# A change to a kernel

A Trainium2 kernel in raw Bass. Each change is traced through the code before it is run; then its result is given, and at the end why.

## The inputs

From the reference program:

~~~python
kernel_name = 'mk_adaln_d2_jaxref_r8_4d150e'
~~~

The reference program's inputs, by name, type and shape:

~~~text
L0_attn_x: float32 [4, 1024, 128]
L0_attn_qkv_w: float32 [384, 128]
L0_attn_out_w: float32 [128, 128]
L0_attn_out_b: float32 [128]
L0_ffn_router_w: float32 [8, 128]
L0_ffn_expert_w1: float32 [8, 512, 128]
L0_ffn_expert_b1: float32 [8, 512]
L0_ffn_expert_w2: float32 [8, 128, 512]
L0_ffn_expert_b2: float32 [8, 128]
L0_c: float32 [4, 128]
L0_wmod: float32 [128, 768]
L1_attn_in_proj_w: float32 [384, 128]
L1_attn_in_proj_b: float32 [384]
L1_attn_out_proj_w: float32 [128, 128]
L1_attn_out_proj_b: float32 [128]
L1_attn_Qp_w: float32 [64, 128]
L1_attn_Qp_b: float32 [64]
L1_attn_Kp_w: float32 [64, 128]
L1_attn_Kp_b: float32 [64]
L1_attn_Vp_w: float32 [128, 128]
L1_attn_Vp_b: float32 [128]
L1_attn_lam: float32 []
L1_attn_ff1_w: float32 [512, 128]
L1_attn_ff1_b: float32 [512]
L1_attn_ff2_w: float32 [128, 512]
L1_attn_ff2_b: float32 [128]
L1_attn_ln1_g: float32 [128]
L1_attn_ln1_b: float32 [128]
L1_attn_ln2_g: float32 [128]
L1_attn_ln2_b: float32 [128]
L1_ffn_Wr: float32 [128, 8]
L1_ffn_W1: float32 [8, 128, 512]
L1_ffn_b1: float32 [8, 512]
L1_ffn_W2: float32 [8, 512, 128]
L1_ffn_b2: float32 [8, 128]
L1_c: float32 [4, 128]
L1_wmod: float32 [128, 768]
~~~

## The kernel

This version passes the check below. Parts that the changes do not touch are left out, as marked.

~~~python
from contextlib import ExitStack
import numpy as np
import concourse.bass as bass
from concourse import mybir
ALU = mybir.AluOpType
ACT = mybir.ActivationFunctionType
AX = mybir.AxisListType
F32 = mybir.dt.float32
BF16 = mybir.dt.bfloat16
F16 = mybir.dt.float16
F32R = mybir.dt.float32r
I32 = mybir.dt.int32
P = 128
B, T, C = 4, 1024, 128
# ... lines 15 to 37 left out
CAPACITY = int(T / E * 1.25)
SA, CA, GA, SB, CB, GB = range(6)
class Alloc:
# ... lines 41 to 47 left out
    def sem(self, name):
        self.sems.append(self.ctx.enter_context(self.nc.semaphore(name + self.tag)))
        return self.sems[-1]
    def sem_ranges(self):
# ... lines 52 to 54 left out
        return [range(first, last + 1) for first, last in zip(firsts, lasts)]
class Steps:
    def __init__(self, eng, sem):
        self.eng, self.sem, self.n = eng, sem, 0
# ... lines 59 to 68 left out
BATCH_TILES = (2 * T // P + E - 1, E * CAPACITY // P)
# ... lines 70 to 72 left out
UNROLL = 4
QUARTERS = 4
class ExpertRows:
    def __init__(self, nc, layer):
        self.tiles = BATCH_TILES[layer]
        self.trash = B * self.tiles * P
        self.cleared = self.trash + (2 * UNROLL * P if layer == 0 else 0)
        self.total = self.cleared if layer == 0 else B * E * T + TRASH_AT * (T - CAPACITY)
        self.width = C if layer == 0 else ROW1
        self.rows = nc.dram_tensor(f"expert_rows{layer}_dram", [self.total, self.width], F32, kind="Internal").ap()
# ... lines 83 to 89 left out
class Moe:
    def __init__(self, a, rows):
        self.tiles, self.slots = rows.tiles, rows.tiles * P
        self.rows = rows.rows
        self.h = a.sb("expert_input", [P, TILES, C])
        self.tile_expert = a.sb("tile_expert", [P, B * self.tiles + UNROLL], I32)
# ... lines 96 to 103 left out
        at = b * NT + i % QUARTERS * (NT // QUARTERS)
# ... lines 105 to 109 left out
    def send_rows(self, g, pool, b, part=0, parts=1, apart=None):
        rows = [(k, n) for k in range(2) for n in range(NT)]
        each = len(rows) // parts
        for k, n in rows[part * each : part * each + each]:
            pool.indirect_dma_start(
                self.rows, bass.IndirectOffsetOnAxis(ap=g.pick0[:, b, k, n : n + 1], axis=0), self.h[:, b * NT + n, :], None
# ... lines 116 to 166 left out
        at = self.free.pop(0)
# ... lines 168 to 222 left out
def front(nc, g, moe, up_nat, down_nat, expert_rows, dram):
# ... lines 224 to 226 left out
    with ExitStack() as ctx:
# ... lines 228 to 236 left out
        mod0 = moe.mod0
# ... lines 238 to 279 left out
        tile_no = a.sb("tile_no", [P, moe.tiles])
        begun = a.sb("begun", [P, 2, moe.tiles, E])
        expert = a.sb("expert", [P, 2 * moe.tiles])
# ... lines 283 to 295 left out
        rows_loaded = a.sem("rows_loaded")
# ... lines 297 to 372 left out
        with nc.Block() as block:
            @block.sync
            def _(sp):
# ... lines 376 to 407 left out
                for dst, src in g.small_loads(dram) + moe.loads(dram):
                    sp.dma_start(dst, src).then_inc(rows_loaded, 16)
# ... lines 410 to 414 left out
                sp.wait_ge(rows_loaded, 16 * len(g.small_loads(dram) + moe.loads(dram)))
# ... lines 416 to 418 left out
            def _(pool):
                step = Steps(pool, pool_vec)
                def first_consts():
# ... lines 422 to 438 left out
                    pool.sem_inc(consts_ready, 1)
                def more_consts():
# ... lines 441 to 449 left out
                    for b in range(B):
                        step(pool.memset(first_row[:, b, :], float(b * moe.slots)))
                    step(pool.memset(moe.tile_expert[:, B * moe.tiles :], 0))
                    step(pool.iota(tile_no[:], pattern=[[1, moe.tiles]], base=0, channel_multiplier=0, allow_small_or_imprecise_dtypes=True))
# ... lines 454 to 460 left out
                    pool.sem_inc(consts_ready, 1)
# ... lines 462 to 468 left out
                def normal(b):
# ... lines 470 to 472 left out
                    for n in range(b * NT, b * NT + NT):
                        ins = pool.tensor_scalar(moe.h[:, n, :], g.x[:, n, :], ln_a.rstd[:, n : n + 1], ln_a.center[:, n : n + 1], ALU.mult, ALU.add)
# ... lines 475 to 517 left out
                def scale_and_shift(b):
# ... lines 519 to 521 left out
                    moe.scale_and_shift(pool, step, b)
                def scale_and_shift_part(b, i):
# ... lines 524 to 526 left out
                    moe.scale_and_shift_part(pool, step, b, i)
                def send(b, q):
# ... lines 529 to 532 left out
                    moe.send_rows(g, pool, b, q, SEND_PARTS)
# ... lines 534 to 551 left out
            def _(dve):
# ... lines 553 to 566 left out
                def keep_columns():
# ... lines 568 to 572 left out
                    dve.sem_inc(small_free[small.at("col")], 1)
# ... lines 574 to 706 left out
                def experts_of_tiles(p):
                    of_pair = [P, 2, moe.tiles, E]
# ... lines 709 to 713 left out
                    step(dve.tensor_scalar(moe.tile_expert[:, 2 * p * moe.tiles : (2 * p + 2) * moe.tiles], expert[:], -1.0, None, ALU.add))
# ... lines 715 to 780 left out
            def _(act):
# ... lines 782 to 784 left out
                def exp_lam():
                    act.wait_ge(rows_loaded, 16 * len(g.small_loads(dram) + moe.loads(dram)))
# ... lines 787 to 793 left out
                def normal(b):
# ... lines 795 to 797 left out
                    for n in range(b * NT, b * NT + NT):
                        ins = act.activation(moe.h[:, n, :], g.x[:, n, :], ACT.Identity, scale=ln_a.rstd[:, n : n + 1], bias=ln_a.center[:, n : n + 1])
# ... lines 800 to 849 left out
                def normal2(b, h):
# ... lines 851 to 853 left out
                    for n in range(b * NT + h * H, b * NT + h * H + H):
                        ins = act.activation(moe.h[:, n, :], g.x[:, n, :], ACT.Identity, scale=ln_b.rstd[:, n : n + 1], bias=ln_b.center[:, n : n + 1])
# ... lines 856 to 902 left out
            def _(pe):
# ... lines 904 to 909 left out
                def done(ins, *key):
                    ins.then_inc(made_big if is_big(*key) else made_small, 1)
                def turn_cond():
                    pe.wait_ge(ident_ready, 1)
                    pe.wait_ge(cond_loaded, 32)
                    done(pe.transpose(take("ct")[:, 0 : 2 * B], cond[:], g.ident[0 : 2 * B, 0 : 2 * B]), "ct")
                def columns():
# ... lines 917 to 921 left out
                    done(ins, "col")
                def mod_rows(b):
                    pe.wait_ge(silu_ready, 1)
                    pe.wait_ge(first_loaded, 64)
                    done(pe.matmul(take("row", b)[:], silu_b[:, b, :], wmod[:, 0, GA * C : 6 * C], start=True, stop=True), "row", b)
                def fold_queries():
                    pe.wait_ge(first_loaded, 64)
                    done(pe.matmul(take("fm")[:, 0:P], nat0[:, 0, :], nat0[:, 1, :], start=True, stop=True), "fm")
                def turn_out():
                    pe.wait_ge(ident_ready, 1)
                    pe.wait_ge(first_loaded, 64)
                    done(pe.transpose(take("wo")[:, 0:P], nat0[:, 3, :], g.ident[:]), "wo")
                def fold_values():
                    wait_kept(pe, "wo")
                    done(pe.matmul(take("fn")[:, 0:P], nat0[:, 2, :], out_t[:], start=True, stop=True), "fn")
                def turn(b, h):
                    wait_normal(pe, b)
                    to = take("tu", b, h)
                    for n in range(H):
                        ins = pe.transpose(to[:, n * P : n * P + P], moe.h[:, b * NT + h * H + n, :], g.ident[:])
                    done(ins, "tu", b, h)
                def queries(b, h):
                    wait_kept(pe, "tu", b, h)
                    wait_kept(pe, "fm")
                    done(pe.matmul(take("g", b, h)[:], fold_qk[:], h_t[:, b % 2, half(h)], start=True, stop=True), "g", b, h)
                def values(b, h):
# ... lines 948 to 953 left out
                    done(ins, "v", b, h)
                def score(b, i):
# ... lines 956 to 962 left out
                    done(pe.matmul(to[:, n - P : n], g.ident[:], g.causal[:], start=False, stop=True), "sc", b, i)
                def turn_probs(b, i, h):
# ... lines 965 to 970 left out
                    done(ins, "pt", b, i, h)
                def attend_row(b, i):
# ... lines 973 to 978 left out
                    done(ins, "pv", b, i)
                def turn2(b, h):
                    pe.wait_ge(xn2_ready, nth("no2", b, h))
                    to = take("tu2", b, h)
                    for n in range(H):
                        ins = pe.transpose(to[:, n * P : n * P + P], moe.h[:, b * NT + h * H + n, :], g.ident[:])
                    done(ins, "tu2", b, h)
                def logits(b, h):
# ... lines 987 to 992 left out
                    done(ins, "lg", b, h)
                def positions(p):
# ... lines 995 to 1010 left out
                    done(ins, "po", p)
                def turn_weights(j):
# ... lines 1013 to 1020 left out
                    done(ins, "wt", j)
                def mods1(i):
# ... lines 1023 to 1025 left out
                    done(
# ... lines 1027 to 1051 left out
def gather(pool, g, picked, b, parts, sem, apart=None):
    for k, n in parts:
        pool.indirect_dma_start(
            picked[k][:, b * NT + n, :], None, g.expert_rows0, bass.IndirectOffsetOnAxis(ap=g.pick0[:, b, k, n : n + 1], axis=0)
# ... lines 1056 to 1058 left out
def experts0(nc, g, moe, picked):
    STEPS = B * moe.tiles // UNROLL
    AHEAD = -(-moe.tiles // UNROLL)
    HALF = UNROLL // 2
    STATS_AT = (16, 20)
    ADDED_FIRST = 8
    with ExitStack() as ctx:
        a = Alloc(nc, ctx, "_experts0")
        x_rows = a.sb("x_rows", [P, UNROLL, C])
        x_t = a.sb("x_t", [C, UNROLL, P])
        up_now = a.sb("up_weights_now", [C, UNROLL, FC, P])
        pre = a.sb("pre", [P, 2, FC, P])
        hidden = a.sb("hidden", [P, 2, FC, P])
        y_rows = a.sb("y_rows", [P, UNROLL, C])
        unread = a.sb("unread", [P, 512])
        filled = a.sem("filled")
        xt_ps = a.ps("xt_ps", [C, UNROLL, P])
        up_ps = [a.ps(f"up_ps{i}", [P, FC, P]) for i in range(2)]
        down_ps = [a.ps(f"down_ps{i}", [P, 512]) for i in range(2)]
        rows_loaded = a.sem("rows_loaded")
        x_turned = a.sem("x_turned")
        x_t_ready = a.sem("x_t_ready")
        up_here = a.sem("up_weights_here")
        up_made = a.sem("up_made")
        pre_ready = a.sem("pre_ready")
# ... lines 1084 to 1090 stand in the diff
        sum_vec = a.sem("sum_vec")
        stats_vec = a.sem("stats_vec")
        summed = a.sem("summed")
        var_ready = a.sem("var_ready")
        rstd_ready = a.sem("rstd_ready")
        up_w = lambda e: g.wt0[:, bass.ds(e * FC + W_UP0, FC), :]
        up_bias = lambda e: g.weights(W_BIAS)[:, bass.ds(e * FC + B_UP0, FC)]
        down_w = lambda e, k: g.wt0[:, bass.ds(e * FC + (W_DOWN0 + k), 1), :].rearrange("p k c -> p (k c)")
        def experts_of(engine, tile, n):
            at = slice(tile, tile + n) if isinstance(tile, int) else bass.ds(tile, n)
            return nc.values_load_multi_w_load_instructions(
                moe.tile_expert[0:1, at],
                engines=(engine,),
                min_val=0,
                max_val=E - 1,
                skip_runtime_bounds_check_because="the router counts the experts that begin at a tile: the first always, all E at most",
            )[1]
        with nc.Block() as block:
            @block.sync
            def _(sp):
# ... lines 1111 to 1126 stand in the diff
                            sp.wait_ge(rows_here, i * UNROLL + 3 * UNROLL)
# ... lines 1128 to 1134 stand in the diff
                fills = [0]
                def fill():
                    fills[0] += 1
                    pool.memset(unread[:], 0.0).then_inc(filled, 1)
                    pool.wait_ge(filled, fills[0])
                for b in range(B):
                    if b >= SENT_EARLY:
                        step.settle()
                        for i in range(SEND_PARTS):
                            moe.send_rows(g, pool, b, i, SEND_PARTS, apart=fill)
                            if b + 1 < B and i < 2 * QUARTERS:
                                moe.scale_and_shift_part(pool, step, b + 1, i)
                    pool.wait_ge(g.rows_sent[b], 16 * 2 * NT)
                    pool.sem_inc(rows_here, moe.tiles)
                pool.sem_inc(rows_here, max(moe.tiles, 2 * UNROLL))
                sums = [weighted_sum(g, picked, b, NT // 2) for b in range(EARLY)]
                def add_up(b):
                    sums[b].pop(0)(pool, step)
                    if not sums[b]:
                        pool.sem_inc(summed, 1)
                def fetch(b, sem, of, behind):
                    for i, (n, k) in enumerate([(n, k) for k in range(2) for n in range(NT)]):
                        gather(pool, g, picked, b, [(k, n)], sem)
                        if i not in behind:
                            fill()
                        else:
# ... lines 1161 to 1174 stand in the diff
                    g.ln1.invert(pool, b).then_inc(rstd_ready, 1)
                pool.wait_ge(g.rows_picked, 2 * (16 * 2 * NT))
                pool.wait_ge(rstd_ready, EARLY)
            @block.vector
            def _(dve):
                def bring_up(e, k):
                    dve.tensor_copy(up_now[:, k % UNROLL], up_w(e)).then_inc(up_here, 1)
                def add_bias(e, tile, k):
                    dve.wait_ge(up_made, tile + 1)
                    dve.tensor_tensor(
                        pre[:, k % 2], up_ps[k % 2][:], up_bias(e).unsqueeze(2).to_broadcast([P, FC, P]), ALU.add
                    ).then_inc(pre_ready, 1)
                def add_down_bias(e, i, tile, k):
                    if k % HALF == 0:
                        dve.wait_ge(y_free, i * 2 + (k // HALF + 1))
                    dve.wait_ge(down_made, tile + 1)
                    dve.tensor_tensor(
                        y_rows[:, k, :], down_ps[k % 2][:, 0:C], moe.b2[:, bass.ds(e, 1), :].rearrange("p e c -> p (e c)"), ALU.add
                    ).then_inc(y_ready, 1)
                dve.sem_inc(y_ready, 2)
                e = experts_of(mybir.EngineType.DVE, 0, UNROLL)
                for k in range(UNROLL):
# ... lines 1197 to 1208 stand in the diff
                done = 0
                for b in range(EARLY):
                    parts = [lambda part=part: part(dve, step) for part in g.ln1.variance(g, b)]
                    def begin(b=b, part=parts[0]):
                        dve.wait_ge(summed, b + 1)
                        part()
                    def last(b=b, part=parts[-1]):
                        part()
                        g.ln1.variance_and_eps(dve, b).then_inc(var_ready, 1)
                    parts = [begin] + parts[1:-1] + [last]
                    with dve.Fori(done, STATS_AT[b]) as i:
                        tiles_of(i, [])
                    done = STATS_AT[b]
# ... lines 1222 to 1229 stand in the diff
                    act.wait_ge(x_turned, i + 1)
                    act.activation(x_t[:], xt_ps[:], ACT.Copy).then_inc(x_t_ready, 1)
                def gelu(tile, k):
                    act.wait_ge(pre_ready, tile + 1)
                    if k >= 2:
                        act.wait_ge(down_made, tile - 1)
                    act.activation(hidden[:, k % 2], pre[:, k % 2], ACT.Gelu).then_inc(hidden_ready, 1)
# ... lines 1237 to 1247 stand in the diff
                    for k in range(UNROLL):
                        ins = pe.transpose(xt_ps[:, k, :], x_rows[:, k, :], g.ident[:])
                    ins.then_inc(x_turned, 1)
                def go_up(tile, k):
                    pe.wait_ge(up_here, tile + 1)
                    for c in range(FC):
                        ins = pe.matmul(up_ps[k % 2][:, c, :], up_now[:, k % UNROLL, c, :], x_t[:, k % UNROLL, :], start=True, stop=True)
                    ins.then_inc(up_made, 1)
                def go_down(e, tile, k):
                    pe.wait_ge(y_ready, tile + 1)
                    for c in range(FC):
                        ins = pe.matmul(down_ps[k % 2][:, 0:C], hidden[:, k % 2, c, :], down_w(e, c), start=(c == 0), stop=(c == FC - 1))
                    ins.then_inc(down_made, 1)
                pe.wait_ge(rows_loaded, 16)
                turn_x()
# ... lines 1263 to 1280 stand in the diff
    def __init__(self, a):
        self.x = a.sb("x", [P, TILES, C])
        self.ident = a.sb("ident", [P, P])
        self.causal = a.sb("causal", [P, P])
        self.minus_half = a.sb("minus_half", [P, 16])
        self.mods = [None, a.sb("mod1", [P, B, 6 * C])]
        self.wt1 = a.sb("weights1_t", [P, W_SLOTS - W_SLOTS_L0, P])
        self.rows = a.sb("bias_rows", [P, len(ROWS), C])
        self.lam = a.sb("lam", [P, 1])
        self.v_bias = a.sb("v_bias", [P, C])
        self.expert_rank = a.sb("expert_rank", [P, E])
        self.before = a.sb("before", [P, P], BF16)
        self.ones_b = a.sb("ones_bf16", [P, P], BF16)
        self.rows_sent = [a.sem(f"rows0_sent{b}") for b in range(B)]
# ... lines 1295 to 1300 stand in the diff
        self.gates0 = a.sb("gates0", [P, B, 2, NT])
        self.pick0 = a.sb("pick0", [P, B, 2, NT], I32)
        self.ln1 = Norm1(a, "ln1", self.minus_half)
    def bias(self, row):
        return self.weights(W_BIAS)[:, row : row + 1]
    def weights(self, slot, n=None):
        w, at = (self.wt0, slot) if slot < W_SLOTS_L0 else (self.wt1, slot - W_SLOTS_L0)
        return w[:, at, :] if n is None else w[:, at : at + n, :]
    def row(self, name):
        return self.rows[:, ROWS.index(name), :]
    def mod_row(self, layer, b, part):
        return self.mods[layer][:, bass.ds(b, 1), part * C : part * C + C].to_broadcast([P, NT, C])
    def small_loads(self, dram):
        return [(self.rows[:, i, :], dram[n].partition_broadcast(P)) for i, n in enumerate(ROWS) if n != "L0_attn_out_b"] + [
            (self.wr1[:], dram["L1_ffn_Wr"]),
            (self.lam[:], dram["L1_attn_lam"].partition_broadcast(P)),
            (self.v_bias[:], dram["L1_attn_in_proj_b"][2 * C : 3 * C].partition_broadcast(P)),
        ]
HEADS, DH = 16, 8
GROUPS = HEADS // 4
PIECES = 2
HIGH_BITS = -(1 << 12)
ONE_BITS = 127 << 23
# ... lines 1324 to 1339 left out
class Fused:
# ... lines 1341 to 1363 left out
        at = slice(group * 32, group * 32 + 32)
# ... lines 1365 to 1375 left out
    def pads(self, eng, pack, value, ready, done):
        for c in range(2):
            rows = slice(c * HALF_ROWS + SHIFT_ROW, c * HALF_ROWS + HALF_ROWS)
            eng.memset(pack[rows].bitcast(I32), value).then_inc(ready, 1)
            eng.wait_ge(ready, done + c + 1)
# ... lines 1381 to 1445 left out
        at = slice(b * NT, b * NT + NT)
        return dve.tensor_scalar(self.var_eps[:, at], self.mean_var[:, at, 1], LN_EPS, None, ALU.add)
    def invert(self, pool, b):
        at = slice(b * NT, b * NT + NT)
        return pool.tensor_tensor(self.rstd[:, at], self.var_eps[:, at], self.minus_half[:, 0:NT], ALU.pow)
    def centers(self, dve, b):
        at = slice(b * NT, b * NT + NT)
# ... lines 1453 to 1476 left out
def combine_and_project(nc, g, f, scratch):
    nth, ring = Nth(PREP_ORDER), prep_ring()
    with ExitStack() as ctx:
# ... lines 1480 to 1523 left out
        sq_stored = f.sq_stored
        root_ready = a.sem("root_ready")
        shift_made = a.sem("shift_made")
        shift_ready = a.sem("shift_ready")
        shift_stored = f.shift_stored
        picked = (f.v, f.sparse_v)
        rows = lambda b: slice(b * NT, b * NT + NT)
        wide = lambda ap: ap.rearrange("p n c -> p (n c)")
        tiled = lambda ap: ap.rearrange("p (n c) -> p n c", c=C)
        def slot_of(*key):
            return ps[ring.at(*key)]
        def wait_made(eng, *key):
            eng.wait_ge(made, ring.number(*key))
        def wait_kept(eng, *key):
            eng.wait_ge(free[ring.at(*key)], ring.emptied_with(*key))
        def wait_normal(eng, b):
            by_dve = b in NORMS_ON_DVE
            before = [c for c in range(B) if (c in NORMS_ON_DVE) == by_dve and nth("norm", c) <= nth("norm", b)]
            eng.wait_ge(xn_ready[by_dve], len(before))
        def keep(ins, *key):
            ins.then_inc(free[ring.at(*key)], 1)
        with nc.Block() as block:
            @block.gpsimd
# ... lines 1547 to 1552 stand in the diff
                def rstds(b):
                    pool.wait_ge(var_ready, nth("stats", b))
                    ln.invert(pool, b).then_inc(rstd_ready, 1)
                def source(b):
                    wait_normal(pool, b)
                    if b == B - 2:
                        pool.wait_ge(center_ready, nth("center", b + 1))
                    after(pool, src_stored, 16 * b)
                    step(pool.tensor_tensor(src[:], xn[:, b % 2], g.mod_row(1, b, CA), ALU.mult))
                    step.settle()
                    pool.tensor_tensor(src[:], src[:], g.mod_row(1, b, SA), ALU.add).then_inc(src_ready, 1)
                def pads():
                    pool.memset(f.v_pad[:], 0.0).then_inc(pads_ready, 1)
                    pool.wait_ge(pads_ready, 1)
                    f.pads(pool, f.q_pack[0], 0, pads_ready, 1)
                    pool.memset(f.v_pad[:, :, :, :, DH : DH + 1], 1.0).then_inc(pads_ready, 1)
                    pool.wait_ge(pads_ready, 4)
                def second_pads():
                    pool.wait_ge(src_ready, nth("src", B - 2))
                    for half in range(2):
                        f.pads(pool, f.k_pack[half], ONE_BITS, pads_ready, 4 + 2 * half)
                def head_masks():
# ... lines 1575 to 1598 left out
            def _(dve):
                step = Steps(dve, vec)
                def keep_cols():
# ... lines 1602 to 1604 left out
                    dve.sem_inc(cols_ready, 1)
                    dve.sem_inc(free[ring.at("cols")], 1)
                    dve.tensor_copy(v_col[:], cols[:, 2 * B : 2 * B + 1].to_broadcast([P, P])).then_inc(v_col_ready, 1)
                def keep_row():
# ... lines 1609 to 1612 left out
                    dve.sem_inc(row_ready, 1)
                    dve.sem_inc(free[ring.at("vrow")], 1)
# ... lines 1615 to 1710 left out
            def _(act):
                def normal(b):
                    if b in NORMS_ON_DVE:
                        return
                    act.wait_ge(center_ready, nth("center", b))
                    if b >= 2:
                        wait_made(act, "turn", b - 2)
                        act.wait_ge(src_ready, nth("src", b - 2))
                    for n in range(NT):
                        at = slice(b * NT + n, b * NT + n + 1)
                        ins = act.activation(xn[:, b % 2, n, :], g.x[:, b * NT + n, :], ACT.Identity, scale=rstd[:, at], bias=center[:, at])
                    ins.then_inc(xn_ready[0], 1)
                def keep_turned(b):
                    wait_made(act, "turn", b)
                    if nth("ht", b) == 1:
                        act.wait_ge(cols_ready, 1)
                    if b >= 2:
                        for name in ("q", "k", "v", "sqk", "sv"):
                            wait_made(act, name, b - 2)
                    keep(
                        act.activation(h_t[:, b % 2], slot_of("turn", b)[:], ACT.Identity, scale=cols[:, b : b + 1], bias=cols[:, B + b : B + b + 1]),
                        "turn",
                        b,
                    )
                def whole(b, n):
                    wait_made(act, QK[n], b)
                    after(act, pieces_stored[n][b % 2], 16 * PIECES * (b // 2))
                    act.activation(pieces[n][:, b % 2, 1], slot_of(QK[n], b)[:], ACT.Identity, bias=g.bias((B_Q1, B_K1)[n])).then_inc(whole_ready, 1)
                def squares(b, n):
                    act.wait_ge(whole_ready, nth("p0", b, n))
                    if b >= 2:
                        wait_made(act, ("nq", "nk")[n], b // 2 - 1)
                    keep(act.activation(square[:, n, b % 2], slot_of(QK[n], b)[:], ACT.Square, bias=g.bias((B_Q1, B_K1)[n])), QK[n], b)
                def keep_sk(b):
                    wait_made(act, "sqk", b)
                    if b >= 2:
                        act.wait_ge(sk_used, 2 * max(nth("skc", c) for c in range(b - 1) if c % 2 == b % 2))
                    act.activation(
                        sk[:, b % 2],
                        slot_of("sqk", b)[RQ : 2 * RQ, :],
                        ACT.Identity,
                        bias=g.bias(B_SK1)[RQ : 2 * RQ],
                        accum_out=sk_sum[RQ : 2 * RQ, b : b + 1],
                    ).then_inc(sk_ready, 1)
                def keep_v(b):
                    wait_made(act, "v", b)
                    keep(act.activation(f.v[:, rows(b), :], tiled(slot_of("v", b)[:]), ACT.Copy), "v", b)
                def warm():
                    act.activation(warmed[:], g.ident[:, 0:1], ACT.Exp).then_inc(warm_done, 1)
                def roots(p):
                    wait_kept(act, "nq", p)
                    act.activation(bound, bound, ACT.Sqrt).then_inc(root_ready, 1)
# ... lines 1763 to 1880 left out
def attend(nc, g, f, scratch):
    STEPS = 4 * NT
    PER = GROUPS * STEPS
    LAST = GROUPS - 1
    HALF = NT // 2
    LOADS = 2 * (2 * PIECES * PIECES + 1)
    with ExitStack() as ctx:
# ... lines 1888 to 1913 left out
        at = a.sb("at", [P, 2])
# ... lines 1915 to 1974 left out
        def over_batches(eng, body, end):
            body(0, True)
            with eng.Fori(1, B) as b:
                body(b, False)
            end(B - 1)
        with nc.Block() as block:
            @block.sync
            def _(sp):
                def store(b, group, made):
                    for t in range(2):
                        sp.wait_ge(out_ready, made(b, group) + t + 1)
                        sp.dma_start(
                            scratch.sparse_out[bass.ds(b, 1), :, 2 * group + t].rearrange("b p c -> (b p) c"), so[:, t, :]
# ... lines 1988 to 1990 left out
                def body(b, first):
                    one = bass.ds(b, 1)
                    for group in range(GROUPS):
                        half = group % 2
                        here = first and group == 0
                        after(sp, scored, b * PER + (group - 1) * STEPS + 1)
# ... lines 1997 to 2015 left out
            def _(pool):
                def stage_values(b, group):
                    after(pool, pv_done, (b * GROUPS + group - 1) * NT)
                    pool.tensor_copy(
                        v_pad[:, group % 2, :, :, 0:DH],
                        f.v[:, bass.ds(b * NT, NT), group * 32 : group * 32 + 32].rearrange("p n (h d) -> p n h d", d=DH),
                    ).then_inc(v_staged, 1)
                def stage_keys(b):
                    pool.tensor_copy(keys[:], f.sparse_k[:, bass.ds(b, 1), :].rearrange("p b t -> p (b t)")).then_inc(keys_staged, 1)
# ... lines 2025 to 2045 left out
                def body(b, last):
                    step = Steps(pool, pool_vec)
                    for group in range(GROUPS):
# ... lines 2049 to 2051 left out
                        elif not last:
                            stage_values(b + 1, 0)
                        sum_squares(step, b, group, 1)
                    rows = g.x[:, bass.ds(b * NT, NT), :]
                    step(pool.tensor_tensor(rows, rows, gated[:, bass.ds(b, 1), :].to_broadcast([P, NT, C]), ALU.add))
                    if not last:
# ... lines 2058 to 2061 left out
                with pool.Fori(1, B - 1) as b:
# ... lines 2063 to 2065 left out
            def _(act):
# ... lines 2067 to 2076 left out
                def body(b, first):
                    for group in range(GROUPS):
# ... lines 2079 to 2091 left out
                        for n in range(STEPS):
                            kt, pair, c = n // 4, n // 2 % 2, n % 2
                            act.wait_ge(scored, b * PER + group * STEPS + n + 2)
# ... lines 2095 to 2110 left out
            def _(pe):
                def score(b, group, n):
# ... lines 2113 to 2115 left out
                    after(pe, exp_done, b * PER + group * STEPS + n - 1)
# ... lines 2117 to 2126 left out
                def values(b, group, kt, c):
                    if c == 0:
                        pe.wait_ge(exp_done, b * PER + group * STEPS + kt * 4 + 4)
# ... lines 2130 to 2152 left out
                def halves(part):
                    return range(part * HALF, part * HALF + HALF)
# ... lines 2155 to 2170 left out
                def sparse_values(b, group, t, part):
                    if part == 0:
                        pe.wait_ge(w_t_ready, (b * GROUPS + group) * 2 + t + 1)
                    for n in halves(part):
                        ins = pe.matmul(
                            misc[:, 0:C],
                            w_t[:, n, :],
                            f.sparse_v[:, bass.ds(b * NT + n, 1), :].rearrange("p n c -> p (n c)"),
# ... lines 2179 to 2183 left out
                def body(b, first):
                    for group in range(GROUPS):
# ... lines 2186 to 2197 left out
                        for n in range(STEPS):
# ... lines 2199 to 2206 left out
                def last_weights(b, t):
                    pe.wait_ge(exp_done, b * PER + LAST * STEPS + STEPS - 1 + t)
# ... lines 2209 to 2228 left out
                pe.sem_inc(scored, 1)
                over_batches(pe, body, end)
            @block.vector
            def _(dve):
# ... lines 2233 to 2235 left out
                def keep_scores(step, b, group, t):
# ... lines 2237 to 2239 left out
                    dve.sem_inc(misc_used, 1)
                    dve.tensor_scalar(nmax[:, t : t + 1], top[:, t : t + 1], -1.0, None, ALU.mult).then_inc(max_ready, 1)
                def heads_out(step, b, group, number):
# ... lines 2243 to 2247 left out
                    for n in range(NT):
                        step(
                            dve.tensor_tensor(
                                f.v[:, bass.ds(b * NT + n, 1), group * 32 : group * 32 + 32].rearrange("p n (j d) -> p (n j) d", d=DH),
# ... lines 2252 to 2258 left out
                    dve.sem_inc(misc_used, 1)
                    step(dve.scalar_tensor_tensor(out=f.doubt[:, 0:1], in0=worst[:, 0:1], scalar=float(np.exp(FLOOR)), in1=f.doubt[:, 0:1], op0=ALU.is_gt, op1=ALU.max))
                def keep_out(step, b, group, t, number):
# ... lines 2262 to 2272 left out
                    if number is not None:
                        dve.wait_ge(out_ready, b * NT + group * 2 + t + 1)
                        dve.sem_inc(misc_used, 2)
# ... lines 2276 to 2301 left out
                def weigh(step, b, group, t):
# ... lines 2303 to 2326 left out
                    if t == 1:
                        tiles = bass.ds(b * NT + 2 * group, 2)
# ... lines 2329 to 2397 left out
def attend_again(nc, g, f, scratch):
    with ExitStack() as ctx:
# ... lines 2400 to 2436 left out
        done = a.sem("done")
# ... lines 2438 to 2448 left out
        stored = a.sem("stored")
# ... lines 2450 to 2453 left out
        with nc.Block() as block:
            @block.sync
            def _(sp):
# ... lines 2457 to 2459 left out
                with sp.If(in_doubt(sp)):
                    with sp.Fori(0, B) as b:
                        with sp.Fori(0, HEADS) as head:
                            at = bass.ds(b, 1)
                            dims = bass.ds(head * DH, DH)
# ... lines 2465 to 2470 left out
                            sp.wait_ge(done, (b * HEADS + head + 1) * NT)
                            sp.sem_inc(sp_rounds, 1)
                    sp.wait_ge(cleared, 1)
                    with sp.Fori(0, B) as b:
                        with sp.Fori(0, NT) as n:
                            for half in range(2):
                                sp.dma_start(
                                    sq[half * RQ : half * RQ + RQ, half, :], scratch.sparse_q[bass.ds(b, 1), :, bass.ds(n * P, P)].rearrange("b r t -> (b r) t")
                                ).then_inc(sq_loaded, 16)
                            sp.dma_start(src[:], scratch.h[bass.ds(b, 1), :, bass.ds(n, 1)].rearrange("b p n c -> (b p n) c")).then_inc(src_loaded, 16)
                            sp.wait_ge(out_ready, b * NT + n + 1)
                            sp.dma_start(scratch.sparse_out[bass.ds(b, 1), :, bass.ds(n, 1)].rearrange("b p n c -> (b p n) c"), so[:]).then_inc(stored, 16)
                            sp.wait_ge(stored, (b * NT + n) * 16 + 16)
                            sp.sem_inc(sp_rounds, 1)
            @block.vector
            def _(dve):
# ... lines 2487 to 2490 left out
                with dve.If(in_doubt(dve)):
                    with dve.Fori(0, B) as b:
                        with dve.Fori(0, HEADS) as head:
                            with dve.Fori(0, NT) as n:
# ... lines 2495 to 2497 left out
                                dve.tensor_copy(q_now[:], q_pack[:, bass.ds(n * P, P)]).then_inc(q_ready, 1)
# ... lines 2499 to 2505 left out
                                dve.tensor_scalar(
                                    f.v[:, bass.ds(b * NT + n, 1), bass.ds(head * DH, DH)].rearrange("p n d -> p (n d)"), out_ps[:, 0:DH], total[:, 0:1], None, ALU.mult
                                ).then_inc(done, 1)
                                step.again()
                    dve.memset(sq[:], 0.0).then_inc(cleared, 1)
                    with dve.Fori(0, TILES) as at:
# ... lines 2512 to 2517 left out
                        with dve.Fori(0, ROUNDS) as _:
# ... lines 2519 to 2542 left out
            def _(act):
                act.wait_ge(flag_ready, 1)
                with act.If(in_doubt(act)):
                    with act.Fori(0, B * HEADS * NT) as at:
# ... lines 2547 to 2550 left out
                        act.wait_ge(done, at + 1)
                    with act.Fori(0, TILES) as at:
# ... lines 2553 to 2557 left out
            def _(pe):
# ... lines 2559 to 2565 left out
                with pe.If(in_doubt(pe)):
                    with pe.Fori(0, B * HEADS * NT) as at:
# ... lines 2568 to 2578 left out
                        pe.wait_ge(done, at + 1)
                    with pe.Fori(0, B) as b:
                        with pe.Fori(0, NT) as n:
                            at = b * NT + n
                            pe.wait_ge(sq_loaded, at * 32 + 32)
                            for c in range(2):
                                ins = pe.matmul(scores_ps[:, c * 512 : c * 512 + 512], sq[:, c, :], f.sparse_k[:, bass.ds(b, 1), :].rearrange("p b t -> p (b t)"), start=True, stop=True)
# ... lines 2586 to 2589 left out
                            for m in range(NT):
                                ins = pe.matmul(
                                    out_ps[:, 0:C],
                                    w_t[:, m * P : m * P + P],
                                    f.sparse_v[:, bass.ds(b * NT + m, 1), :].rearrange("p n c -> p (n c)"),
# ... lines 2595 to 2619 left out
keep_x.0.2 send.1.6 keep_n3.6 go_up.0.0.0 go_up.0.0.1 relu.0.0.0 send.1.7 relu.0.0.1 go_up.0.1.0 gt.0.0 pos.2 exps.2 invert2.7 send.1.8 go_down.0.0
index.2 go_up.0.1.1 relu.0.1.0 send.1.9 gate.2 relu.0.1.1 logits.6 go_up.0.2.0 go_up.0.2.1 send.1.10 update.7 relu.0.2.0 relu.0.2.1 go_up.0.3.0
send.1.11 go_up.0.3.1 bias.0.0 root3.7 gt.0.1 go_down.0.1 send.1.12 invert3.7 relu.0.3.0 bias.0.1 norm3.7 gt.0.2 go_down.0.2 send.1.13 gt.0.3
go_up.0.4.0 bias.0.2 turn_y.0.0 relu.0.3.1 turn_n3.7 gt.0.4 send.1.14 keep_n3.7 go_up.0.4.1 keep_y.0.0 go_down.0.3 relu.0.4.0 send.1.15 relu.0.4.1
go_up.0.5.0 logits.7 relu.0.5.0 bias.0.3 gt.0.5 go_up.0.5.1 send.2.0 load_x.1 go_down.0.4 best.3 relu.0.5.1 turn_y.0.1 go_up.0.6.0 send.2.1
go_up.0.6.1 relu.0.6.0 mix.0.0 relu.0.6.1 send.2.2 bias.0.4 exps.3 sg.1 gt.0.6 turn_x.1.0 send.2.3 go_down.0.5 keep_y.0.1 go_up.0.7.0 send.2.4
go_up.0.7.1 relu.0.7.0 pos.3 gate.3 keep_x.1.0 turn_x.1.1 relu.0.7.1 send.2.5 turn_x.1.2 mix.0.1 keep_x.1.1 index.3 keep_x.1.2 send.2.6 bias.0.5
gt.0.7 go_down.0.6 gt.0.8 send.2.7 turn_y.0.2 go_up.1.0.0 bias.0.6 keep_y.0.2 go_up.1.0.1 relu.1.0.0 turn_y.0.3 send.2.8 go_down.0.7 relu.1.0.1
go_up.1.1.0 bias.0.7 go_up.1.1.1 send.2.9 relu.1.1.0 keep_y.0.3 go_down.1.0 relu.1.1.1 go_up.1.2.0 send.2.10 turn_y.0.4 relu.1.2.0 go_up.1.2.1
bias.1.0 mix.0.2 gt.0.9 relu.1.2.1 keep_y.0.4 send.2.11 go_down.1.1 send.2.12 gt.1.0 go_up.1.3.0 bias.1.1 go_up.1.3.1 gt.1.1 relu.1.3.0 send.2.13
turn_y.1.0 go_down.1.2 keep_y.1.0 relu.1.3.1 go_up.1.4.0 send.2.14 go_up.1.4.1 relu.1.4.0 mix.0.3 bias.1.2 relu.1.4.1 gt.1.2 send.2.15 gt.1.3
go_down.1.3 gt.1.4 send.3.0 go_up.1.5.0 gt.1.5 go_up.1.5.1 relu.1.5.0 bias.1.3 mix.0.4 send.3.1 relu.1.5.1 send.3.2 go_down.1.4 gt.1.6 load_x.2
add.0.0 go_up.1.6.0 send.3.3 go_up.1.6.1 bias.1.4 relu.1.6.0 add.0.1 turn_y.1.1 go_down.1.5 relu.1.6.1 gt.1.7 send.3.4 turn_y.1.2 go_up.1.7.0 bias.1.5
keep_y.1.1 mix.1.0 relu.1.7.0 store.0 send.3.5 sg.2 send.3.6 turn_x.2.0 keep_y.1.2 store.1 go_up.1.7.1 go_down.1.6 keep_x.2.0 send.3.7 relu.1.7.1
mix.1.1 bias.1.6 gt.1.8 send.3.8 gt.1.9 turn_x.2.1 gt.2.0 turn_y.1.3 send.3.9 keep_x.2.1 go_down.1.7 keep_y.1.3 turn_x.2.2 mix.1.2 keep_x.2.2
send.3.10 bias.1.7 gt.2.1 send.3.11 go_up.2.0.0 gt.2.2 turn_y.1.4 relu.2.0.0 go_up.2.0.1 keep_y.1.4 mix.1.3 send.3.12 relu.2.0.1 gt.2.3 send.3.13
go_up.2.1.0 gt.2.4 go_up.2.1.1 relu.2.1.0 go_down.2.0 gt.2.5 send.3.14 relu.2.1.1 go_up.2.2.0 bias.2.0 go_up.2.2.1 relu.2.2.0 send.3.15 go_down.2.1
relu.2.2.1 go_up.2.3.0 bias.2.1 go_up.2.3.1 relu.2.3.0 go_down.2.2 relu.2.3.1 turn_y.2.0 bias.2.2 go_up.2.4.0 keep_y.2.0 go_up.2.4.1 relu.2.4.0
go_down.2.3 relu.2.4.1 go_up.2.5.0 bias.2.3 go_up.2.5.1 relu.2.5.0 mix.1.4 relu.2.5.1 go_down.2.4 add.1.0 load_x.3 gt.2.6 turn_y.2.1 go_up.2.6.0
bias.2.4 go_up.2.6.1 relu.2.6.0 add.1.1 go_down.2.5 keep_y.2.1 relu.2.6.1 turn_y.2.2 go_up.2.7.0 go_up.2.7.1 relu.2.7.0 store.2 mix.2.0 sg.3
relu.2.7.1 bias.2.5 keep_y.2.2 store.3 turn_x.3.0 go_down.2.6 keep_x.3.0 gt.2.7 turn_x.3.1 bias.2.6 turn_x.3.2 keep_x.3.1 mix.2.1 gt.2.8 keep_x.3.2
gt.2.9 go_down.2.7 gt.3.0 go_up.3.0.0 gt.3.1 go_up.3.0.1 relu.3.0.0 bias.2.7 turn_y.2.3 mix.2.2 keep_y.2.3 relu.3.0.1 go_up.3.1.0 gt.3.2 go_down.3.0
relu.3.1.0 gt.3.3 go_up.3.1.1 turn_y.2.4 relu.3.1.1 mix.2.3 bias.3.0 keep_y.2.4 go_up.3.2.0 gt.3.4 go_up.3.2.1 relu.3.2.0 go_down.3.1 gt.3.5
relu.3.2.1 go_up.3.3.0 bias.3.1 go_up.3.3.1 relu.3.3.0 go_down.3.2 relu.3.3.1 go_up.3.4.0 bias.3.2 go_up.3.4.1 relu.3.4.0 turn_y.3.0 go_down.3.3
keep_y.3.0 relu.3.4.1 go_up.3.5.0 go_up.3.5.1 relu.3.5.0 mix.2.4 bias.3.3 relu.3.5.1 go_down.3.4 add.2.0 gt.3.6 store.4 turn_y.3.1 go_up.3.6.0
bias.3.4 go_up.3.6.1 relu.3.6.0 add.2.1 turn_y.3.2 go_down.3.5 gt.3.7 relu.3.6.1 store.5 go_up.3.7.0 keep_y.3.1 go_up.3.7.1 relu.3.7.0 mix.3.0
# ... lines 2646 to 2669 left out
MIX_TILES = 2
# ... lines 2671 to 2675 left out
def tail_rings():
    turns, ups, outs, downs = Ring(2), Ring(2), Ring(2), Ring(1)
    walk(
        TAIL_ORDER,
        dict(
# ... lines 2681 to 2688 left out
            go_up=lambda b, e, pair: ups.take("expert", b, e, pair),
# ... lines 2690 to 2696 left out
def tail(nc, g, f_v, scratch, expert_rows, dram, out_dram):
    turns, ups, outs, downs = tail_rings()
    SLOTS = E * CAPACITY
    with ExitStack() as ctx:
# ... lines 2701 to 2797 left out
        with nc.Block() as block:
# ... lines 2799 to 2817 left out
            def _(pool):
# ... lines 2819 to 2830 left out
                def send(b, i):
# ... lines 2832 to 2837 left out
                    pool.indirect_dma_start(
                        expert_rows.rows, bass.IndirectOffsetOnAxis(ap=send_to[:, b, k, n : n + 1], axis=0), n3[:, b % 3, n, :], None
# ... lines 2840 to 3156 left out
            def _(pe):
# ... lines 3158 to 3240 left out
                def go_up(b, e, pair):
                    if b == 0 and e == 0:
                        pe.wait_ge(weights_loaded, 32)
                    for n in range(len(TURN_PARTS)):
                        turned("x", b, n)
                    key = ("expert", b, e, pair)
                    slot = ups.at(*key)
                    after(pe, up_free[slot], ups.emptied_before(*key))
                    for i in range(2):
                        k = 2 * pair + i
                        ins = pe.matmul(
                            up_ps[slot][:, i * 256 : i * 256 + CAPACITY], up_w[:, e, k * P : k * P + P], x_t[:, e * CAPACITY : (e + 1) * CAPACITY], start=True, stop=True
                        )
                    ins.then_inc(up_made, 1)
# ... lines 3255 to 3261 left out
                def turn_y(b, p):
                    last = ((p + 1) * MIX_TILES * P - 1) // CAPACITY
                    pe.wait_ge(down_free, downs.number(b, last))
# ... lines 3265 to 3294 left out
                walk(
                    TAIL_ORDER,
                    dict(
# ... lines 3298 to 3308 left out
                        go_up=go_up,
# ... lines 3310 to 3314 left out
def adaln_program(nc, dram, out):
    with ExitStack() as whole:
        g = Shared(Alloc(nc, whole))
        rows = [ExpertRows(nc, layer) for layer in range(2)]
# ... lines 3319 to 3322 left out
        with ExitStack() as attention:
            sparse_v = Alloc(nc, attention).sb("sparse_v", [P, TILES, C])
            with ExitStack() as layer0:
                a = Alloc(nc, layer0)
                g.wt0 = a.sb("weights0_t", [P, W_SLOTS_L0, P])
                moe = Moe(a, rows[0])
                front(nc, g, moe, v, sparse_v, rows, dram)
                experts0(nc, g, moe, (v, sparse_v))
# ... lines 3331 to 3392 left out
~~~

## The check

Each version is built for the chip and then run in the instruction-level simulator with its race detector on. The run must end, and the outputs must be finite and agree with the reference within bounds. A version can fail by a data race, a semaphore race, a deadlock, NaN or inf, wrong values, a read of memory that it has not written, or a refusal by the build. The simulator fills memory that was never written with NaN and refuses most reads of bytes that still belong to an earlier tile.

## Change 1, to the kernel above

~~~diff
--- before.py
+++ after.py
@@ -1084,7 +1084,7 @@
         hidden_ready = a.sem("hidden_ready")
         down_made = a.sem("down_made")
         y_ready = a.sem("y_ready")
-        stored = a.sem("stored")
+        stored = g.results_stored
         y_free = a.sem("y_free")
         rows_here = a.sem("rows_here")
         sp_rounds = a.sem("sp_rounds")
@@ -1111,16 +1111,18 @@
                 rows = lambda of, at: of[bass.ds(at * (UNROLL * P), UNROLL * P), :].rearrange("(n p) c -> p n c", p=P)
                 sp.wait_ge(rows_here, UNROLL)
                 sp.dma_start(x_rows[:], moe.rows[0 : UNROLL * P, :].rearrange("(n p) c -> p n c", p=P)).then_inc(rows_loaded, 16)
-                sp.sem_inc(y_free, 1)
+                sp.sem_inc(y_free, 2)
                 sp.wait_ge(x_turned, 1)
                 sp.sem_inc(sp_rounds, 1)
                 sp.wait_ge(rows_here, 2 * UNROLL)
                 sp.dma_start(x_rows[:], moe.rows[UNROLL * P : 2 * UNROLL * P, :].rearrange("(n p) c -> p n c", p=P)).then_inc(rows_loaded, 16)
-                with sp.Fori(0, STEPS) as i:
+                def store_results(i, k):
+                    sp.wait_ge(y_ready, i * UNROLL + (HALF * (k + 1) + 2))
+                    at = bass.ds(i * (UNROLL * P) + k * HALF * P, HALF * P)
+                    sp.dma_start(moe.rows[at, :].rearrange("(n p) c -> p n c", p=P), y_rows[:, k * HALF : (k + 1) * HALF, :]).then_inc(stored, 16)
+                with sp.Fori(0, STEPS - 1) as i:
                     for k in range(2):
-                        sp.wait_ge(y_ready, i * UNROLL + (HALF * (k + 1) + 2))
-                        at = bass.ds(i * (UNROLL * P) + k * HALF * P, HALF * P)
-                        sp.dma_start(moe.rows[at, :].rearrange("(n p) c -> p n c", p=P), y_rows[:, k * HALF : (k + 1) * HALF, :]).then_inc(stored, 16)
+                        store_results(i, k)
                         if k == 0:
                             sp.wait_ge(x_turned, i + 2)
                             sp.sem_inc(sp_rounds, 1)
@@ -1128,7 +1130,9 @@
                             sp.dma_start(x_rows[:], rows(moe.rows, i + 2)).then_inc(rows_loaded, 16)
                         sp.wait_ge(stored, i * 32 + (k + 1) * 16)
                         sp.sem_inc(y_free, 1)
-                sp.wait_ge(rows_loaded, (STEPS + 2) * 16)
+                for k in range(2):
+                    store_results(STEPS - 1, k)
+                sp.wait_ge(rows_loaded, (STEPS + 1) * 16)
             @block.gpsimd
             def _(pool):
                 step = Steps(pool, sum_vec)
@@ -1161,14 +1165,14 @@
                             if of == 0 and i == behind[0]:
                                 pool.wait_ge(g.rows_picked, 16 * 2 * NT)
                             add_up(of)
-                pool.wait_ge(y_free, 2 * AHEAD + 1)
+                pool.wait_ge(y_free, 2 * AHEAD + 2)
                 fetch(0, g.rows_picked, None, ())
-                pool.wait_ge(y_free, 2 * (2 * AHEAD) + 1)
+                pool.wait_ge(y_free, 2 * (2 * AHEAD) + 2)
                 fetch(1, g.second_picked, 0, range(1, 11))
                 pool.wait_ge(g.second_picked, 16 * 2 * NT)
                 for _ in range(ADDED_FIRST):
                     add_up(1)
-                pool.wait_ge(y_free, 3 * (2 * AHEAD) + 1)
+                pool.wait_ge(y_free, 3 * (2 * AHEAD) + 2)
                 fetch(2, g.rows_picked, 1, range(10 - ADDED_FIRST))
                 for b in range(EARLY):
                     pool.wait_ge(var_ready, b + 1)
@@ -1197,12 +1201,14 @@
                     bring_up(e[k], k)
                 for k in range(2):
                     add_bias(e[k], k, k)
-                def tiles_of(i, between):
+                def tiles_of(i, between, last=False):
                     e = experts_of(mybir.EngineType.DVE, i * UNROLL, 2 * UNROLL)
                     for k in range(UNROLL):
-                        add_bias(e[k + 2], i * UNROLL + (k + 2), k)
+                        if not last or k + 2 < UNROLL:
+                            add_bias(e[k + 2], i * UNROLL + (k + 2), k)
                         add_down_bias(e[k], i, i * UNROLL + k, k)
-                        bring_up(e[k + UNROLL], k)
+                        if not last:
+                            bring_up(e[k + UNROLL], k)
                         for part in between[k : k + 1]:
                             part()
                 step = Steps(dve, stats_vec)
@@ -1222,8 +1228,9 @@
                     for at in range(0, len(parts), UNROLL):
                         tiles_of(done, parts[at : at + UNROLL])
                         done += 1
-                with dve.Fori(done, STEPS) as i:
-                    tiles_of(i, [])
+                for at in range(done, STEPS - 1):
+                    tiles_of(at, [])
+                tiles_of(STEPS - 1, [], last=True)
             @block.scalar
             def _(act):
                 def keep_x(i):
@@ -1237,11 +1244,13 @@
                 keep_x(0)
                 for k in range(2):
                     gelu(k, k)
-                with act.Fori(0, STEPS) as i:
+                with act.Fori(0, STEPS - 1) as i:
                     for k in range(UNROLL):
                         if k == 1:
                             keep_x(i + 1)
                         gelu(i * UNROLL + (k + 2), k + 2)
+                for k in range(UNROLL - 2):
+                    gelu((STEPS - 1) * UNROLL + (k + 2), k + 2)
             @block.tensor
             def _(pe):
                 def turn_x():
@@ -1263,18 +1272,22 @@
                 pe.wait_ge(x_t_ready, 1)
                 for k in range(2):
                     go_up(k, k)
-                with pe.Fori(0, STEPS) as i:
+                def tiles_of(i, last):
                     e = experts_of(mybir.EngineType.PE, i * UNROLL, UNROLL)
                     for k in range(UNROLL):
                         tile = i * UNROLL + k
                         pe.wait_ge(hidden_ready, tile + 1)
-                        if k == 2:
+                        if not last and k == 2:
                             pe.wait_ge(x_t_ready, i + 2)
-                        go_up(i * UNROLL + (k + 2), k + 2)
-                        if k == 1:
+                        if not last or k + 2 < UNROLL:
+                            go_up(i * UNROLL + (k + 2), k + 2)
+                        if not last and k == 1:
                             pe.wait_ge(rows_loaded, i * 16 + 32)
                             turn_x()
                         go_down(e[k], tile, k)
+                with pe.Fori(0, STEPS - 1) as i:
+                    tiles_of(i, False)
+                tiles_of(STEPS - 1, True)
         g.spent += a.sem_ranges()
 ROWS = ["L0_attn_out_b", "L1_attn_out_proj_b", "L1_attn_Vp_b", "L1_attn_ff2_b", "L1_attn_ln1_g", "L1_attn_ln1_b", "L1_attn_ln2_g", "L1_attn_ln2_b"]
 class Shared:
@@ -1295,6 +1308,7 @@
         self.rows_picked = a.sem("rows_picked")
         self.half_picked = a.sem("half_picked")
         self.second_picked = a.sem("second_rows_picked")
+        self.results_stored = a.sem("expert_results_stored")
         self.zeros = a.sb("zeros", [P, C])
         self.wr1 = a.sb("router1", [C, E])
         self.gb0 = a.sb("expert_gate0", [P, B, C])
@@ -1547,6 +1561,8 @@
             def _(pool):
                 step = Steps(pool, pool_vec)
                 def pick(i):
+                    if i == 0:
+                        pool.wait_ge(g.results_stored, 2 * 16 * (B * BATCH_TILES[0] // UNROLL))
                     all_parts = [(k, n) for n in range(NT) for k in range(2)]
                     n = len(all_parts) // PICKS
                     gather(pool, g, picked, B - 1, all_parts[i * n : i * n + n], g.half_picked if i < PICKS // 2 else last_picked)
~~~

### Trace

1. Hunks, in diff order.
- `stored` becomes `g.results_stored`, which outlives the phase.
- SP: the initial `y_free` increment goes from 1 to 2. The loop runs `STEPS - 1` trips and two stores follow it without a wait. The final `rows_loaded` wait falls from `(STEPS + 2) * 16` to `(STEPS + 1) * 16`. The wait on `stored` after the last two stores is gone.
- Pool: three `y_free` thresholds rise by one.
- DVE: `tiles_of` gains `last`, and the tail `Fori` becomes a Python range plus one last call.
- ACT: `STEPS - 1` trips, then two GELUs.
- PE: body in a function, `STEPS - 1` trips, then a last call.
- `Shared` gains one semaphore.
- The next phase's `pick(0)` waits for `2 * 16 * (B * BATCH_TILES[0] // UNROLL)`.

2. Constants. The tail order names experts 0 to 7, so E is 8. `BATCH_TILES[0]` is 16 + 7 = 23, `STEPS` = 4 * 23 / 4 = 23, `AHEAD` = 6, and there are 92 tiles.

3. Does `y_free` starting at 2 let DVE overwrite rows being stored? DVE at step i, k=0 waits for 2i+1, so 2i-1 stores are complete. The last of those is half 0 of step i-1, the half about to be overwritten. At k=2 it waits for 2i+2, so 2i stores are complete, including half 1 of step i-1. At step 0 it needs 1 and 2, and 2 is there at once. At step 22 it needs 45 and 46; the loop ends at 2 + 44 = 46. Each loop increment follows `sp.wait_ge(stored, i * 32 + (k + 1) * 16)` with one store in flight, so the protection is exact.

4. Pool thresholds. 2*6+2 = 14 means 12 stores, 24 tiles, at least batch 0's 23. 26 means 24 stores, 48 tiles, at least 46. 38 means 36 stores, 72 tiles, at least 69. The maximum of 46 meets all three.

5. Loads. Two come before the loop and 22 in it, 24 in all, and SP waits for 24 * 16. The last trip, i=21, loads step 23, rows 11776 to 12287. Those lie in the 1024 rows counted after `trash`, which the earlier loop also loaded. `rows_here` must reach 84 + 12 = 96 there; the pool raises it to 92 + 23 = 115. PE turns once before the loop and 22 times in it, so `x_turned` reaches 23, which SP needs at i=21 and ACT needs in `keep_x(22)`.

6. The last step.
- `up_here` is 4 + 22*4 = 92, and PE's `go_up` of tile 91 wants 92.
- `up_made` is 2 + 88 + 2 = 92, and DVE's `add_bias` of tile 91 wants 92.
- `pre_ready` and `hidden_ready` also end at 92, as the last `gelu` and the last `go_down` want.
- `y_ready` ends at 2 + 92 = 94, and SP's last store wants 88 + 4 + 2 = 94.
- DVE reads `tile_expert` 88 to 95, inside its 96 columns.
- PE skips the `x_t_ready` wait and the turn only where no tile of a step 23 follows. Tiles 90 and 91 use `x_t` of step 22, already awaited at i=21, k=2.

No hang shows in these counts.

7. DVE's tail. Would `tiles_of(22)` run twice? It would only if `done` were already 23 after the second set of parts, that is, more than eight variance parts from step 20. The lines of `variance` are left out, so this stays open; no printed line makes it happen.

8. Do the two last stores sharing `results_stored` make a partial count? SP's largest wait in the loop is 21*32 + 32 = 704, met before either is issued. The next wait is the pool's 32 * 23 = 736, the sum of all 46. The Trainium skill warns that two DMAs in flight on one semaphore can satisfy an intermediate threshold; here only the full total is waited for, so all data has landed. The DRAM rows that batch 3's gathers read are therefore safe, provided `pick(0)` is the first pick.

9. The stores also read SBUF: `y_rows[:, k * HALF : (k + 1) * HALF, :]`. Who keeps those bytes? Before the change SP's last trip waited for `stored`, so the block could not finish with a read of `y_rows` pending. Now SP ends with the `rows_loaded` wait, which concerns other DMAs. On SP, issuing a store is not completing it. The Trainium skill gives the ordering as the completion semaphore: DMAs run on 16 engines, and nothing orders them across those.

`y_rows` comes from `Alloc(nc, ctx, "_experts0")`, so its space is freed at `experts0`'s exit, and `layer0` ends right after. It lies some 20 KiB into that phase's buffers (x_rows 2, x_t 2, up_now 8, pre 4, hidden 4 with FC 4). The following phase opens some of its own allocations (`src`, `pieces`) in the space that `wt0`, `moe` and these released.

10. Does `pick(0)`'s wait close that? It holds only the pool queue. ACT's `normal(b)` waits for `center_ready`, and for `src_ready` only from b=2. `keep_turned` and `whole` wait for PE products and stored pieces. For the first batches, whose `rstd` was already computed in `experts0`, no printed wait passes through the pool after `pick(0)`. A first-batch ACT or DVE write over the old `y_rows` bytes would then be unordered with the store's read. Exact addresses, and the line order in which the pool calls `pick(0)` against `pads`, are left out, so the overlap is likely but not proved. The gathers into `picked` use tiles that outlive the phase; `y_rows` does not.

11. Other legality. The added PE and DVE calls use integer tile indices, which `experts_of` handles with a slice, and no new operand crosses engines. One more semaphore is kept alive, and its sum cannot be formed from the printed lines.

12. Weighing. The shortened pipeline counts balance and the DRAM side is closed by the 736 wait. The riskiest access is the last two stores' reads of `y_rows`, which outlive the buffer, with only the pool queue waiting for them. If a buffer of the next phase covers those bytes and is written by ACT, DVE or PE for a first batch, the race detector should report an unordered write against the DMA read. The forecast is a data race, with real doubt because the placement is unseen.

Verdict before the run: it fails with a data race (chance of passing: 45 in 100).

### Result

The version failed with a data race.

~~~text
RaceCondition: Single-core race (core 0)
WRITE(k_pieces_prep) without proper synchronization with prior op READ(y_rows_experts0) that updates expert_results_stored to 720, but this WRITE only waited on expert_results_stored >= 704. The prior op is SDMA packets on HWDGE queue of SP (qSPDynamicHW) engines 0,1,2,3,4,5,6,7,8,9,10,11,12,13,14,15 (#109 on engine 0).
Prior Instruction I-2923 :  SP DMACopy wait:S[y_ready_experts0]>=92 out=[dt.float32@expert_rows0_dram_set+1441792:[[128, 128], [16384, 2], [1, 128]]] in=[dt.float32@y_rows_experts0_set:[[512, 128], [128, 2], [1, 128]]] queue=qSPDynamicHW mode=Copy oob_is_err=True cce_op=AluOpType.bypass single_packet=False ant_dge_precooked=True  update:S[expert_results_stored]+=16
Current Instruction I-5149 : ACT Activation wait:S[made_prep]>=8 out=[dt.float32@k_pieces_prep_set+1024:[[4096, 128], [1, 1024]]] in=[dt.float32@ps3_prep_set:[[1024, 128], [1, 1024]], dt.float32@weights1_t_set+165:[[2048, 128], [1, 1]], 1, 0] func=ActivationFunctionType.Identity  update:S[whole_ready_prep]++1
~~~

## Trying a fix

Steps 9 and 10 found it. `READ(y_rows_experts0)` at `y_ready` 92 is the last step's half-0 store, raising `expert_results_stored` from 704 to 720. `WRITE(k_pieces_prep)` at element 1024 is ACT's `whole` with `n` 1. The full 736 must precede that write, keeping the stores in flight across the phases.

~~~diff
--- before.py
+++ after.py
@@ -1750,4 +1750,6 @@
                     )
                 def whole(b, n):
+                    if n == 1:
+                        act.wait_ge(g.results_stored, 2 * 16 * (B * BATCH_TILES[0] // UNROLL))
                     wait_made(act, QK[n], b)
                     after(act, pieces_stored[n][b % 2], 16 * PIECES * (b // 2))
~~~

The wait for 736 orders both late reads before ACT's write. `y_rows` is 512 elements wide and meets elements 1024 to 2047 of the 4096 in `k_pieces`, so neither half can reach another buffer. DVE's piece writes likely follow `whole_ready`, but their lines are left out; one made earlier could still race. The stores need nothing from this phase, so no deadlock arises and no space is added. Chance of passing: 80 in 100.

The patched version passed the check.

The run confirms that waiting for 736 in `whole` clears the fault in the simulator; the patched version was not run on a chip. The patch cures the fault and keeps the stores in flight across the phases. ACT gives up the freedom to run ahead of them there, and the wait repeats without effect for later batches. That DVE's piece writes follow `whole_ready` was a guess at left-out lines; the pass reports no race there. The patch guards the buffer that lies over `y_rows` in this build; with another placement the wait might have to stand before another write.

## Why change 1 failed

Before the change, the last trip's `sp.wait_ge(stored, i * 32 + (k + 1) * 16)` kept the phase open until both halves of `y_rows` had been read.

The deciding rule is the Trainium skill's: a DMA's completion semaphore at its full count is what orders later work after it. A chip could be harmed too, because nothing ordered the overwrite after the store's read. The failing version was not run on a chip.

The trace in hindsight. The trace's forecast of a data race was right. Steps 9 and 10 decided it.

Step 12 is false in "written by ACT, DVE or PE": PE has no SBUF write port, so of those three only ACT or DVE could write those bytes. In step 1, "without a wait" holds only for `stored`: each of the two last stores still waits for `y_ready`, as the message's `S[y_ready_experts0]>=92` shows.

The counts 704, 736, 96, 24 * 16 and 92 hold on recount.

Step 9 rested on the unprinted FC and on left-out lines for "`layer0` ends right after"; step 10 left the overlap as likely, and the message settles it. The patched version's pass bears out the balance of step 6 and the full-count wait of step 8, and speaks against the last step running twice, which step 7 left open.

To carry over. When a change moves a DMA's completion wait out of the phase that owns its SBUF source, check every engine and DMA that may write the released bytes next, not only the engine that reads the DMA's destination.
